# A change to a kernel

A Trainium2 kernel in raw Bass. Each change is traced through the code before it is run; then its result is given, and at the end why.

## The inputs

From the reference program:

~~~python
kernel_name = 'mk_conv_attn_hybrid_d4_conv_nchw512_r4_bdd4ac'
~~~

The reference program's inputs, by name, type and shape:

~~~text
x: float32 [2, 128, 16, 16]
L0_conv_wq: float32 [16, 128]
L0_conv_bq: float32 [16]
L0_conv_wk: float32 [16, 128]
L0_conv_bk: float32 [16]
L0_conv_wv: float32 [128, 128]
L0_conv_bv: float32 [128]
L0_conv_gamma_pos: float32 [1]
L0_conv_gamma_chan: float32 [1]
L0_conv_alpha: float32 [1]
L0_conv_beta: float32 [1]
L1_conv_weight: float32 [128, 128, 3, 3]
L1_conv_bias: float32 [128]
L1_conv_mask_weight: float32 [128]
L1_conv_filter: float32 [128, 1]
L2_attn_W_Q: float32 [128, 128]
L2_attn_b_Q: float32 [128]
L2_attn_W_K: float32 [128, 128]
L2_attn_b_K: float32 [128]
L2_attn_W_V: float32 [128, 128]
L2_attn_b_V: float32 [128]
L2_attn_W_O: float32 [128, 128]
L2_attn_b_O: float32 [128]
L2_ffn_Wr: float32 [8, 128]
L2_ffn_br: float32 [8]
L2_ffn_W1: float32 [8, 128, 256]
L2_ffn_b1: float32 [8, 256]
L2_ffn_W2: float32 [8, 256, 128]
L2_ffn_b2: float32 [8, 128]
L3_attn_l_in_w: float32 [384, 128]
L3_attn_l_in_b: float32 [384]
L3_attn_l_out_w: float32 [128, 128]
L3_attn_l_out_b: float32 [128]
L3_attn_g_in_w: float32 [384, 128]
L3_attn_g_in_b: float32 [384]
L3_attn_g_out_w: float32 [128, 128]
L3_attn_g_out_b: float32 [128]
L3_attn_ffn_w1: float32 [512, 128]
L3_attn_ffn_b1: float32 [512]
L3_attn_ffn_w2: float32 [128, 512]
L3_attn_ffn_b2: float32 [128]
L3_attn_ln1_g: float32 [128]
L3_attn_ln1_b: float32 [128]
L3_attn_ln2_g: float32 [128]
L3_attn_ln2_b: float32 [128]
L3_ffn_gate_w: float32 [128, 16]
L3_ffn_routing_bias: float32 [16]
L3_ffn_w1: float32 [16, 128, 1365]
L3_ffn_w2: float32 [16, 128, 1365]
L3_ffn_w3: float32 [16, 1365, 128]
L3_ffn_sw1: float32 [128, 1365]
L3_ffn_sw2: float32 [128, 1365]
L3_ffn_sw3: float32 [1365, 128]
~~~

## The kernel

This version passes the check below. Parts that the changes do not touch are left out, as marked.

~~~python
from contextlib import ExitStack
import concourse.bass as bass
from concourse import mybir
F32 = mybir.dt.float32
BF16 = mybir.dt.bfloat16
F32R = mybir.dt.float32r
ALU = mybir.AluOpType
ACT = mybir.ActivationFunctionType
AX = mybir.AxisListType
C = 128
B = 2
SIDE = 16
PIX = SIDE * SIDE
N = B * PIX
NT = N // 128
# ... lines 16 to 21 left out
E3, K3, H3 = 16, 4, 1365
HT = -(-H3 // 128)
H_LAST = H3 - (HT - 1) * 128
H_PAD = HT * 128
SLOTS = 128
HALF = SLOTS // 2
BLOCKS = -(-N // HALF)
STREAMS = {(0, 0): (0, 7, 8, 15), (1, 0): (14, 9, 6, 1), (0, 1): (13, 10, 5, 2), (1, 1): (3, 4, 11, 12)}
RUN = E3 // len(STREAMS)
MIN_PAIRS = 7
MAX_PAIRS = 20
NI = MAX_PAIRS + 2
STEPS3 = 2 * NI
ROW_ID, ROW_WEIGHT, ROW_EXPERT, ROW_W = C, C + 1, C + 1 + K3, C + 1 + 2 * K3
GROUPS = [(0, 4), (4, 8), (8, HT)]
# ... lines 37 to 46 left out
L3_COLS = [("g_in", 3 * C), ("l_in", 3 * C), ("g_out", 2 * C), ("l_out", 2 * C), ("ffn1", FF), ("ffn2", FT * C),
           ("g_bq", 2), ("l_bq", 2), ("g_bk", 1), ("l_bk", 1), ("ffn_b1", FT), ("gate", E3)]
ROWS = [("bv", C), ("bV", C), ("bO", C), ("br", E2), ("g_bv", C), ("l_bv", C), ("g_out_b", C), ("l_out_b", C), ("ffn_b2", C), ("ln1_g", C), ("ln1_b", C),
        ("ln2_g", C), ("ln2_b", C), ("routing_bias", E3)]
# ... lines 51 to 91 left out
BESIDE = {"denominators": {3: 0, UNITS_B + 1: 1}, "spread": {4: 0, UNITS_B + 3: 1}, "project": {UNITS_B + 4: 0}}
BESIDE_BANK = {("denominators", 0): 4, ("spread", 0): 4, ("denominators", 1): 5, ("spread", 1): 5, ("denominators", 2): 4,
             ("spread", 2): 0}
# ... lines 95 to 109 left out
def build(nc, x_in, conv_w, taps_w, att_w, experts2_w, b2_w, l3_w, rows_w, sw1_in, sw2_in, sw3_in, w1_in, w2_in, w3_in, sorted_rows, out):
    with ExitStack() as ctx:
        sems = {}
        def sem(name):
            if name not in sems:
                sems[name] = ctx.enter_context(nc.semaphore(name))
            return sems[name]
        def sb(name, shape, dt=F32):
            return ctx.enter_context(nc.sbuf_tensor(name, shape, dt))
# ... lines 119 to 121 left out
        late_room = sb("late_room", [128, LATE])
# ... lines 123 to 138 left out
        bank = [ctx.enter_context(nc.psum_tensor(f"bank{i}", [128, 512], F32)) for i in range(8)]
# ... lines 140 to 154 left out
        def row(name, mid=None):
            a, n = ROW_AT[name]
            r = rows[:, a:a + n]
            return r if mid is None else r.unsqueeze(1).broadcast_to([128, mid, n])
# ... lines 159 to 162 left out
        ones = sb("ones", [128, 128])
# ... lines 164 to 169 left out
        order = sb("order", [128, E3, E3])
        minus_expert = sb("minus_expert", [128, E3])
        before2 = sb("before2", [128, E2, E2])
        stream_at = sb("stream_at", [128, len(STREAMS), RUN])
        blank = sb("blank", [128, ROW_W])
        earlier_bf = sb("earlier_bf", [128, 128], BF16)
        ones_bf = sb("ones_bf", [128, 128], BF16)
        slot_no = sb("slot_no", [128, (BLOCKS + 1) * HALF])
        x0 = room("layers01", [128, B, PIX])
        q0 = room("layers01", [C8, N])
        k0 = room("layers01", [C8, N])
# ... lines 181 to 215 left out
        token_rows = sb("token_rows", [128, NT, ROW_W])
        y = [None if k == LN_END3 else token_rows[:, :, 0:C] if k == LN_FFN3 else sb(f"y{k}", [128, NT, C])
             for k in range(6)]
        yT = [None if k == LN_END3 else sb(f"yT{k}", [128, N]) for k in range(6)]
# ... lines 220 to 224 left out
        nothing = sb("nothing", [1, 1])
# ... lines 226 to 241 left out
        eqT = room("layer2", [128, N])
        rd2 = sb("rd2", [128, NT * HEADS])
        rden2 = room("layer2", [128, NT, HEADS, HD])
        num2 = room("layer2", [128, N])
        heads2 = room("layer2", [128, N])
# ... lines 247 to 254 left out
        comb2T = sb("comb2T", [E2, N])
        ew2 = [room("experts2", [128, EXPERT2_N]) for p in range(STEPS2)]
        h2 = late("early", [128, 4, N])
        q3 = [[room("keys", [128, N]) for half in range(2)] for s in "gl"]
        k3 = [room("keys", [128, N]) for s in "gl"]
# ... lines 260 to 269 left out
        hf3 = room("keys", [128, FT, N])
        lg3 = sb("lg3", [128, NT, E3])
        m3 = sb("m3", [128, NT])
        NS = len(STREAMS)
        e3 = sb("e3", [128, NT, K3])
        s3 = sb("s3", [128, NT])
        lgm3 = sb("lgm3", [128, NT, K3])
        best = sb("best", [128, NT, 8])
        best_at = sb("best_at", [128, NT, 8], mybir.dt.uint32)
        best_no = token_rows[:, :, ROW_EXPERT:ROW_EXPERT + K3]
        same = room("mixture", [128, NT, K3, E3])
# ... lines 281 to 286 stand in the diff
        chosen_no = sb("chosen_no", [128, NT * K3])
        row_base = sb("row_base", [128, NT * K3])
        row_no = sb("row_no", [128, NT * K3], mybir.dt.int32)
        halves = sb("halves", [128, E3])
        keys3 = sb("keys3", [128, E3])
        keys_left = sb("keys_left", [128, E3])
        ranked = sb("ranked", [128, E3])
        placed = room("mixture", [128, E3, E3])
# ... lines 295 to 304 left out
        plan_int = sb("plan_int", [1, 2, 2, NI, 2], mybir.dt.int32)
# ... lines 306 to 309 left out
        w3 = [[sb(f"w3_0{x}", [128, HT, C]) for x in range(2)], [late("late", [128, HT, C]) for x in range(2)]]
        silu = room("mixture", [128, 2, 512])
        hs = room("mixture", [128, 3, N])
        he = room("mixture", [128, 2, HT, SLOTS])
        xe = room("mixture", [128, 2, SLOTS])
        outT = room("mixture", [128, B, PIX])
        slot_rows = sb("slot_rows", [128, 2, ROW_W])
        spread = sb("spread", [128, 2, N], F32R)
# ... lines 318 to 320 left out
        slot_weights = sb("slot_weights", [128, K3])
# ... lines 322 to 324 left out
        def _(sp):
# ... lines 326 to 334 left out
            sp.dma_start(sorted_rows.rearrange("k p w -> p k w"), blank[:].unsqueeze(1).broadcast_to([128, STEPS3, ROW_W]))\
# ... lines 336 to 343 left out
            def load_down(p, x, a3):
                full = (HT - 1) * 128
                sp.dma_start(w3[p][x][:, 0:HT - 1, :], a3[0:full, :].rearrange("(t p) d -> p t d", p=128))\
                    .then_inc(sem(f"down_in{p}{x}"), 16)
                sp.dma_start(w3[p][x][0:H_LAST, HT - 1, :], a3[full:H3, :]).then_inc(sem(f"down_in{p}{x}"), 16)
            load_up(0, 0, sw1_in, sw2_in)
            load_down(0, 0, sw3_in)
            def up_weights(e):
                return (w1_in[bass.ds(e, 1), :, :].rearrange("e c h -> c (e h)"),
                        w2_in[bass.ds(e, 1), :, :].rearrange("e c h -> c (e h)"))
            def down_weights(e):
                return w3_in[bass.ds(e, 1), :, :].rearrange("e h d -> (e h) d")
            def expert(k, x):
                return sp.value_load(plan_int[0:1, 0, x, :, :].rearrange("a i l -> a (i l)")[:, bass.ds(k, 1)],
                                     min_val=0, max_val=E3 - 1)
            def is_other(k, x):
                return sp.value_load(plan_int[0:1, 1, x, :, :].rearrange("a i l -> a (i l)")[:, bass.ds(k, 1)],
                                     min_val=0, max_val=1)
            sp.wait_ge(sem("plan_ready"), 1)
# ... lines 363 to 370 left out
            sp.wait_ge(sem("sb_mm"), HT)
# ... lines 372 to 374 left out
            def load_rows(p, k):
                sp.wait_ge(sem("spread_ready"), k)
                sp.dma_start(slot_rows[:, p, :], sorted_rows[bass.ds(k, 1), :, :].rearrange("k p w -> (k p) w"))\
                    .then_inc(sem(f"rows_in{p}"), 16)
            def load_step(p, k):
# ... lines 380 to 383 left out
                for x in range(2):
                    with sp.If(other[x] > 0):
                        load_up(p, x, *up_weights(e[x]))
                    with sp.If(other[x] < 1):
                        sp.sem_inc(sem(f"up_in{p}{x}"), 32)
                sp.wait_ge(sem("down_mm"), k + 1)
                sp.sem_inc(sem("down_seen"), 1)
                for x in range(2):
                    with sp.If(other[x] > 0):
# ... lines 393 to 398 stand in the diff
                load_step(1, 2 * i)
                load_step(0, 2 * i + 1)
            single = sp.value_load(pairs_int[0:1, 1:2], min_val=0, max_val=1)
            with sp.If(single > 0):
                load_step(1, 2 * n_pairs)
            with sp.If(single < 1):
# ... lines 405 to 409 left out
        def _(pool):
            def select(out, pattern, base, mult, op, fill):
                return nc.gpsimd.affine_select(out=out, in_=out, compare_op=op, fill=fill, base=base, pattern=pattern,
                                               channel_multiplier=mult)
            made = [0]
            def make(ins):
                made[0] += 1
                ins.then_inc(sem("pool_step"), 1)
                pool.wait_ge(sem("pool_step"), made[0])
# ... lines 419 to 422 left out
            nc.gpsimd.memset(ones[:], 1.0).then_inc(sem("ident_made"), 1)
# ... lines 424 to 428 left out
            nc.gpsimd.iota(ramp[:], pattern=[[1, SIDE]], base=1, channel_multiplier=0,
# ... lines 430 to 446 left out
            make(select(edge_band[:], [[-HEADS, EDGE_K]], 2 * WINDOW * HEADS, 1, ALU.is_ge, MASKED))
            make(nc.gpsimd.tensor_copy(ident_bf[:], ident[:]))
            make(nc.gpsimd.memset(earlier_bf[:], 1.0))
            make(select(earlier_bf[:], [[1, 128]], -1, -1, ALU.is_ge, 0.0))
            make(nc.gpsimd.iota(slot_no[:], pattern=[[1, (BLOCKS + 1) * HALF]], base=0, channel_multiplier=0,
                                allow_small_or_imprecise_dtypes=True))
# ... lines 453 to 460 stand in the diff
            make(nc.gpsimd.memset(order[:], 0.0))
            for (x, l), ranks in STREAMS.items():
                for j, r in enumerate(ranks):
                    to = (2 * x + l) * RUN + j
                    make(nc.gpsimd.memset(order[:, to, r:r + 1], 1.0))
            pool.sem_inc(sem("masks_made"), 1)
# ... lines 467 to 470 left out
            make(nc.gpsimd.memset(vg[:], 0.0))
            make(nc.gpsimd.memset(vl[:], 0.0))
            make(nc.gpsimd.memset(vg[:, :, :, HD:HD + 1], 1.0))
            make(nc.gpsimd.memset(vl[:, :, :, HD:HD + 1], 1.0))
            pool.sem_inc(sem("values_made"), 1)
            pool.wait_ge(sem("plan_ready"), 1)
# ... lines 477 to 482 stand in the diff
            for t in range(NT):
                for c in range(K3):
# ... lines 485 to 493 stand in the diff
            tr = nc.tensor.transpose
            def keep_warm(b, products):
                for _ in range(products):
                    mm(bank[b][:, :], ones_bf[:], ones_bf[:].unsqueeze(1).broadcast_to([128, 4, 128]),
                       start=True, stop=True)
            pe.sem_inc(sem("expert2_mm"), CREDIT)
            pe.sem_inc(sem("down_mm"), 1)
            pe.sem_inc(sem("scatter_mm"), 1)
            pe.sem_inc(sem("b3_mm"), len(GROUPS))
# ... lines 503 to 641 left out
                pe.wait_ge(sem("heads2_ready"), t // 2 + 1)
                last = mm(bank[0][:, 128 * t:128 * t + 128], heads2[:, 128 * t:128 * t + 128], ca("WO"),
                          start=True, stop=True)
            last.then_inc(sem("att2_mm"), 1)
            ln_transpose(LN_FFN2, 4, spare=2)
            yt = yT[LN_FFN2]
# ... lines 648 to 654 stand in the diff
            pe.wait_ge(sem("eqT_ready"), 1)
            def hidden2(i, p):
                e = STEPS2 * i + p
                pe.wait_ge(sem(f"ew2_in{p}"), 16 * i + 16)
                pe.wait_ge(sem("h2_ready"), 2 * e + 2)
                for half in range(2):
# ... lines 661 to 711 left out
            def scores(u):
# ... lines 713 to 727 left out
                if kind == "l":
                    for r in range(ROWS4):
                        mm(bank[r][:, 0:2 * n], ident_bf[:], band[:].unsqueeze(1).broadcast_to([128, 2, n]),
# ... lines 731 to 801 left out
            def spread_quotients(n):
                pe.wait_ge(sem("rd3_ready"), n + 1)
                for q in range(4):
                    last = mm(bank[BESIDE_BANK["spread", n]][:, 128 * q:128 * q + 128],
# ... lines 806 to 830 left out
            def beside(u):
# ... lines 832 to 834 left out
                for n in (BESIDE["spread"].get(u),):
# ... lines 836 to 891 left out
                        last = mm(bank[0 if b else 6][:, 128 * t:128 * t + 128], hf3[:, f, token:token + 128],
                                  c3("ffn2")[:, C * f:C * f + C], start=(f == 0 and t == 0),
                                  stop=(f == FT - 1 and t == 1), skip_group_check=True)
                last.then_inc(sem("ffn3_mm"), 1)
            ln_transpose(LN_FFN3, 5, spare=1)
            yt = yT[LN_FFN3]
# ... lines 898 to 904 stand in the diff
                if t == 0:
                    pe.wait_ge(sem("up_in00"), 32)
                mm(bank[t % 2][:, :], w1[0][0][:, 128 * t:128 * t + 128], yt[:], start=True, stop=True)\
                    .then_inc(sem("sa_mm"), 1)
                mm(bank[2 + t % 2][:, :], w2[0][0][:, 128 * t:128 * t + 128], yt[:], start=True, stop=True)\
                    .then_inc(sem("sb_mm"), 1)
            def shared_down(t):
                m = 128 if t < HT - 1 else H_LAST
# ... lines 913 to 917 left out
            def places():
                pe.wait_ge(sem("chosen_ready"), 1)
                flat = chosen_bf[:].rearrange("p t e -> p (t e)")
                mm(bank[6][:, 0:NT * E3], earlier_bf[:], flat, start=True, stop=False, skip_group_check=True)
                for t in range(NT - 1):
                    mm(bank[6][:, E3 * (t + 1):E3 * NT].rearrange("p (t e) -> p t e", e=E3), ones_bf[:],
                       chosen_bf[:, t, :].unsqueeze(1).broadcast_to([128, NT - 1 - t, E3]),
                       start=False, stop=False, skip_group_check=True)
                for t in range(NT):
# ... lines 927 to 932 stand in the diff
            def scatter(p):
                mm(bank[7][:, :], ye_hi[:, p, :], spread[:, p, :], start=False, stop=False, skip_group_check=True)
                return mm(bank[7][:, :], ye_lo[:, p, :], spread[:, p, :], start=False, stop=False, skip_group_check=True)
# ... lines 936 to 948 stand in the diff
            shared_down(HT - 1).then_inc(sem("down_mm"), 1)
            def compute(p, k, uses, last_step=False):
                for x in range(2):
                    count = uses + (p == 0 and x == 0)
                    pe.wait_ge(sem(f"up_in{p}{x}"), 32 * count)
                pe.wait_ge(sem("xe_ready"), k + 1)
                for g, (t0, t1) in enumerate(GROUPS):
                    slot = (3 * (1 - p) + g) % 2
                    pe.wait_ge(sem("he_ready"), 3 * k + g + 1)
                    for w, b, name in ((w1, slot, "a3_mm"), (w2, 2 + slot, "b3_mm")):
                        for t in range(t0, t1):
                            for x in range(2):
                                to = SLOTS * (t - t0) + HALF * x
                                for r in (0, HALF):
                                    last = mm(bank[b][r:r + HALF, to:to + HALF],
                                              w[p][x][:, 128 * t + r:128 * t + r + HALF],
                                              xe[:, p, HALF * x:HALF * x + HALF], start=True, stop=True,
# ... lines 966 to 974 left out
                for t in range(HT):
# ... lines 976 to 978 left out
                    m = 128 if t < HT - 1 else H_LAST
                    for x in range(2):
                        r = HALF * x
                        last = mm(bank[5][r:r + HALF, 0:C], he[0:m, p, t, r:r + HALF], w3[p][x][0:m, t, :],
                                  start=(t == 0), stop=(t == HT - 1), tile_position=(0, r))
                last.then_inc(sem("down_mm"), 1)
            n_pairs = pe.value_load(pairs_int[0:1, 0:1], min_val=MIN_PAIRS, max_val=MAX_PAIRS)
# ... lines 986 to 988 left out
            single = pe.value_load(pairs_int[0:1, 1:2], min_val=0, max_val=1)
            with pe.If(single > 0):
                compute(1, 2 * n_pairs, n_pairs + 1, last_step=True)
                pe.wait_ge(sem("ye_ready"), 2 * n_pairs + 2)
                scatter(1).then_inc(sem("out_mm"), 1)
            with pe.If(single < 1):
                pe.wait_ge(sem("ye_ready"), 2 * n_pairs + 1)
                scatter(0).then_inc(sem("out_mm"), 1)
        @block.scalar
# ... lines 998 to 1005 stand in the diff
            act.wait_ge(sem("conv_in"), 16)
            act.wait_ge(sem("q0_mm"), 1)
            nc.scalar.activation(q0[:], bank[0][0:C8, :], ACT.Identity, bias=cc("bq")[0:C8, :]).then_inc(sem("q0_ready"), 1)
            act.wait_ge(sem("x0T_mm"), 1)
            copy(x0T[:].rearrange("p t c -> p (t c)"), bank[3][:, :]).then_inc(sem("x0T_ready"), 1)
            for b in range(B):
                act.wait_ge(sem("nmax0_ready"), b + 1)
                for t in range(2):
                    nc.scalar.activation(p0[:, b, t, :], bank[4 + b][:, PIX * t:PIX * t + PIX], ACT.Exp,
                                         bias=nmax0[:, b, t:t + 1], accum_out=sum0[:, b, t:t + 1])\
                        .then_inc(sem("exp0"), 1)
            act.wait_ge(sem("minc_ready"), 1)
            for b in range(B):
                nc.scalar.activation(pc[:, b, :], bank[6][:, C * b:C * b + C], ACT.Exp, bias=minc[:, b:b + 1], scale=-1.0,
                                     accum_out=sumc[:, b:b + 1]).then_inc(sem("expc"), 1)
# ... lines 1021 to 1028 stand in the diff
                nc.scalar.activation(nothing[:], ones[0:1, 0:1], func).then_inc(sem("act_prepared"), 1)
                prepared[0] += 1
                act.wait_ge(sem("act_prepared"), prepared[0])
            prepared = [0]
            def deviation(k):
                prepare(ACT.Sqrt)
                act.wait_ge(sem("lmv_ready"), k + 1)
                nc.scalar.activation(lsd[:, k, :], lmv[:, k, :, 1], ACT.Sqrt, bias=eps[:]).then_inc(sem("lsd_ready"), 1)
# ... lines 1037 to 1046 left out
            prepare(ACT.Exp)
            for b in range(B):
                act.wait_ge(sem("knmax_ready"), 1)
                nc.scalar.activation(ek[:, b, :], bank[0][:, PIX * b:PIX * b + PIX], ACT.Exp, bias=knmax[:, b:b + 1],
# ... lines 1051 to 1054 left out
            nc.scalar.activation(eq[:].rearrange("p t c -> p (t c)"), qs[:].rearrange("p g c -> p (g c)"), ACT.Exp)\
# ... lines 1056 to 1063 left out
            nc.scalar.activation(e2[:], lg2[:], ACT.Exp).then_inc(sem("exps_ready"), 1)
# ... lines 1065 to 1078 left out
            prepare(ACT.Exp)
# ... lines 1080 to 1089 left out
            def exps(u):
# ... lines 1091 to 1093 left out
                if kind == "e":
                    act.wait_ge(sem("nmax3_ready"), PART_AT[u] + 1)
                    nc.scalar.activation(p3[0:EDGE, u % 2, 0, 0:EDGE_K], bank[0][0:EDGE, 0:EDGE_K], ACT.Exp,
# ... lines 1097 to 1099 left out
                for r in range(ROWS4):
                    act.wait_ge(sem("nmax3_ready"), PART_AT[u] + r + 1)
                    for half in range(2):
                        last = nc.scalar.activation(p3[:, u % 2, r, m * half:m * half + m],
                                                    bank[r][:, m * half:m * half + m], ACT.Exp,
# ... lines 1105 to 1139 left out
            nc.scalar.activation(e3[:], lgm3[:], ACT.Exp).then_inc(sem("exps_ready"), 1)
            for t in range(HT):
# ... lines 1142 to 1145 left out
            def activate(p, k):
                for g, (t0, t1) in enumerate(GROUPS):
                    slot = (3 * (1 - p) + g) % 2
                    n = SLOTS * (t1 - t0)
# ... lines 1150 to 1158 left out
            n_pairs = act.value_load(pairs_int[0:1, 0:1], min_val=MIN_PAIRS, max_val=MAX_PAIRS)
# ... lines 1160 to 1162 left out
            single = act.value_load(pairs_int[0:1, 1:2], min_val=0, max_val=1)
# ... lines 1164 to 1166 left out
        def _(dve):
            tt = nc.vector.tensor_tensor
            ts = nc.vector.tensor_scalar
            stt = nc.vector.scalar_tensor_tensor
# ... lines 1171 to 1174 left out
            def settle(ins=None):
                if ins is not None:
                    note(ins)
                dve.wait_ge(sem("dve_step"), done[0])
            def flat(x):
                return x.rearrange("p a b -> p (a b)")
            dve.sem_inc(sem("y2_added"), CREDIT)
            dve.sem_inc(sem("he_ready"), CREDIT)
            dve.sem_inc(sem("ye_ready"), 1)
            dve.sem_inc(sem("spread_ready"), 1)
# ... lines 1185 to 1187 left out
            note(stt(mix[:, 2:3], cc("alpha"), 1.0, cc("beta"), ALU.add, ALU.add))
            settle(stt(mask_w[:], cc("filter"), 1.0, cc("mask_weight"), ALU.is_equal, ALU.mult))
            note(ts(mask_w[:], mask_w[:], -2.0 / (SIDE - 1), None, ALU.mult))
            dve.wait_ge(sem("k0_mm"), 1)
            ts(k0[:], bank[1][0:C8, :], cc("bk")[0:C8, :], None, ALU.add).then_inc(sem("k0_ready"), 1)
# ... lines 1193 to 1203 left out
            for b in range(B):
                dve.wait_ge(sem("exp0"), 2 * b + 2)
                settle(nc.vector.reciprocal(sum0[:, b, :], sum0[:, b, :]))
                settle(ts(sum0[:, b, :], sum0[:, b, :], mix[:, 0:1], None, ALU.mult))
                for t in range(2):
                    ts(p0[:, b, t, :], p0[:, b, t, :], sum0[:, b, t:t + 1], None, ALU.mult).then_inc(sem("p0_ready"), 2)
            dve.wait_ge(sem("expc"), B)
            settle(nc.vector.reciprocal(sumc[:], sumc[:]))
            settle(ts(sumc[:], sumc[:], mix[:, 1:2], None, ALU.mult))
            for b in range(B):
                ts(pc[:, b, :], pc[:, b, :], sumc[:, b:b + 1], None, ALU.mult).then_inc(sem("pc_ready"), 1)
            dve.wait_ge(sem("pcT_mm"), 1)
            nc.vector.tensor_copy(flat(pcT[:]), bank[2][:, 0:B * C]).then_inc(sem("pcT_ready"), 1)
            for b in range(B):
                dve.wait_ge(sem("layer0_mm"), b + 1)
                settle(stt(x1[:, b, :], x0[:, b, :], mix[:, 2:3], bank[7 - 4 * b][:, 0:PIX], ALU.mult, ALU.add))
# ... lines 1220 to 1222 left out
            dve.sem_inc(sem("moments_ready"), 1)
# ... lines 1224 to 1234 left out
            settle(tt(weighted[:].rearrange("p k b h -> p (k b) h"), sums[:].rearrange("p k b h -> p (k b) h"),
                      ramp[:].unsqueeze(1).broadcast_to([128, 2 * B, SIDE]), ALU.mult))
            dve.wait_ge(sem("group_mm"), 2)
            ts(gvar[:], bank[1][:, 0:B], EPS, None, ALU.add).then_inc(sem("gvar_ready"), 1)
            settle(nc.vector.tensor_reduce(moment[:], weighted[:], AX.X, ALU.add))
            note(stt(total[:], gm[:], -float(PIX), total[:], ALU.mult, ALU.add))
            note(stt(moment[:], gm[:].unsqueeze(1).broadcast_to([128, 2, B]), -float(SIDE * sum(range(SIDE + 1))),
                     moment[:], ALU.mult, ALU.add))
            dve.wait_ge(sem("gsd_ready"), 1)
            def newton(r, r0, sd, v, tmp):
                settle(nc.vector.reciprocal(r0, sd))
                settle(tt(tmp, r0, r0, ALU.mult))
                settle(stt(tmp, tmp, -0.5, v, ALU.mult, ALU.mult))
                settle(stt(r, tmp, 1.5, r0, ALU.add, ALU.mult))
            dve.wait_ge(sem("gvar_ready"), 1)
            newton(gr[:, 2, :], gr[:, 1, :], gr[:, 0, :], gvar[:], gr[:, 3, :])
            for b in range(B):
                note(ts(gn[:, b, :, :].rearrange("p h w -> p (h w)"), x1[:, b, :], gm[:, b:b + 1], gr[:, 2, b:b + 1],
                        ALU.subtract, ALU.mult))
            r = gr[:, 2, :]
            note(tt(moment[:], moment[:], r.unsqueeze(1).broadcast_to([128, 2, B]), ALU.mult))
            settle(tt(total[:], total[:], r, ALU.mult))
            settle(ts(total[:], total[:], 1e-9, None, ALU.max))
            settle(nc.vector.reciprocal(total[:], total[:]))
            settle(tt(mu[:], moment[:], total[:].unsqueeze(1).broadcast_to([128, 2, B]), ALU.mult))
            settle(ts(mu[:], mu[:], 1.0, float(SIDE), ALU.max, ALU.min))
            settle(ts(mu[:], mu[:], ROUND, ROUND, ALU.add, ALU.subtract))
            d = dist[:].rearrange("p k b h -> p (k b) h")
            settle(tt(d, ramp[:].unsqueeze(1).broadcast_to([128, 2 * B, SIDE]),
                      mu[:].rearrange("p k b -> p (k b)").unsqueeze(2).broadcast_to([128, 2 * B, SIDE]), ALU.subtract))
            settle(stt(d, d, -1.0, d, ALU.mult, ALU.max))
            note(ts(dist[:, 0, :, :], dist[:, 0, :, :], mask_w[:], 1.0, ALU.mult, ALU.add))
            settle(ts(dist[:, 1, :, :], dist[:, 1, :, :], mask_w[:], None, ALU.mult))
            dve.wait_ge(sem("pad_made"), 1)
            for b in range(B):
                settle(tt(mask[:, b, :, :], dist[:, 0, b, :].unsqueeze(2).broadcast_to([128, SIDE, SIDE]),
                          dist[:, 1, b, :].unsqueeze(1).broadcast_to([128, SIDE, SIDE]), ALU.add))
                settle(stt(mask[:, b, :, :], mask[:, b, :, :], -1.0, gn[:, b, :, :], ALU.max, ALU.mult))
                ts(pad[:, b, 1:1 + SIDE, 1:1 + SIDE], mask[:, b, :, :], 0.0, None, ALU.max).then_inc(sem("pad_ready"), 1)
            def add_conv(b):
                dve.wait_ge(sem("conv_mm"), b + 1)
                stt(x2[:, b, :], bank[1 if b else 2][:, 0:PIX], cc("conv_bias"), x1[:, b, :], ALU.add, ALU.add)\
# ... lines 1277 to 1279 left out
            def measure(k, src, tiles, gain=None):
# ... lines 1281 to 1285 left out
                if tiles[-1] == NT - 1:
                    last.then_inc(sem("lmv_ready"), 1)
                    dve.wait_ge(sem("lmv_ready"), k + 1)
                    note(ts(lve[:, k, :], lmv[:, k, :, 1], EPS, None, ALU.add))
                else:
                    settle(last)
                if gain is not None:
                    for t in tiles:
                        note(stt(z3[:, t, :], src(t), lmv[:, k, t, 0:1], gain, ALU.subtract, ALU.mult))
            def normalise(k, src, gain=None, shift=None, out=None, measured=0):
# ... lines 1296 to 1299 left out
                for t in range(NT):
                    if gain is None:
                        ins = ts(y[k][:, t, :], src(t), lmv[:, k, t, 0:1], lr[:, k, t:t + 1], ALU.subtract, ALU.mult)
                    else:
                        ins = stt((y[k] if out is None else out)[:, t, :], z3[:, t, :], lr[:, k, t:t + 1], shift(t),
# ... lines 1305 to 1322 left out
            ts(knmax[:], kmax[:], -1.0, None, ALU.mult).then_inc(sem("knmax_ready"), 1)
            settle(ts(kq[:], kmax[:], ca("bK"), ca("bQ"), ALU.add, ALU.add))
            dve.wait_ge(sem("ident_made"), 1)
            for b in range(B):
                ts(kqb[:, b, :], ones[:], kq[:, b:b + 1], None, ALU.mult).then_inc(sem("kqb_ready"), 1)
# ... lines 1328 to 1331 left out
            tt(qs[:], bank[1][:, :].rearrange("p (g c) -> p g c", c=HD),
               qmax[:].unsqueeze(2).broadcast_to([128, NT * HEADS, HD]), ALU.subtract).then_inc(sem("qs_ready"), 1)
# ... lines 1334 to 1337 left out
            for b in range(B):
                last = ts(ksum[:, b, :], head_mask[:], sek[:, b:b + 1], None, ALU.mult)
            last.then_inc(sem("kv_ready"), 1)
            dve.wait_ge(sem("kv_mm"), 1)
            tt(kv[:], bank[5][:, 0:B * C].rearrange("p (b c) -> p b c", b=B),
               head_block[:].unsqueeze(1).broadcast_to([128, B, C]), ALU.mult).then_inc(sem("kv_ready"), 1)
# ... lines 1344 to 1347 left out
            nc.vector.tensor_copy(rden2[:].rearrange("p t h c -> p (t h) c"),
                                  rd2[:].unsqueeze(2).broadcast_to([128, NT * HEADS, HD])).then_inc(sem("rden2_ready"), 1)
# ... lines 1350 to 1357 left out
            def logits(lg, b, n, bias, m):
                settle(tt(lg[:], bank[b][:, 0:NT * n].rearrange("p (t e) -> p t e", e=n), row(bias, NT), ALU.add))
                settle(nc.vector.tensor_reduce(m[:], lg[:], AX.X, ALU.max))
                return tt(lg[:], lg[:], m[:].unsqueeze(2).broadcast_to([128, NT, n]), ALU.subtract)
            def tiles(x, n):
                return x.rearrange("p (t e) f -> p t e f", t=NT)
            def compare(x, cmp, n):
                other = x[:].unsqueeze(2).broadcast_to([128, NT, n, n])
                own = x[:].unsqueeze(3).broadcast_to([128, NT, n, n])
                note(tt(tiles(cmp[:, 0, :, :], n), other, own, ALU.is_gt))
                settle(tt(tiles(cmp[:, 1, :, :], n), other, own, ALU.is_equal))
            def precede(cmp, earlier, n):
                settle(tt(tiles(cmp[:, 1, :, :], n), tiles(cmp[:, 1, :, :], n),
                          earlier[:].unsqueeze(1).broadcast_to([128, NT, n, n]), ALU.mult))
# ... lines 1372 to 1378 stand in the diff
            settle(nc.vector.reciprocal(s2[:], s2[:]))
            settle(tt(pr2[:], e2[:], s2[:].unsqueeze(2).broadcast_to([128, NT, E2]), ALU.mult))
            compare(pr2, cmp2, E2)
            precede(cmp2, before2, E2)
            rank(rank2, cmp2)
            stt(comb2[:], rank2[:], 2.0, pr2[:], ALU.is_lt, ALU.mult).then_inc(sem("comb2_ready"), 1)
            dve.wait_ge(sem("comb2_ready"), 1)
            nc.vector.tensor_copy(t4[:], t3[:]).then_inc(sem("t4_added"), 1)
            for part in (spread, ye_hi, ye_lo):
                note(ts(part[:, 0, :], slot_no[:, 0:part.shape[2]], 0.0, None, ALU.mult))
            with dve.Fori(0, E2 // STEPS2) as i:
                for p in range(STEPS2):
# ... lines 1391 to 1393 left out
                    for t in range(NT):
                        last = stt(t4[:, t, :], bank[2 + p % 2][:, 128 * t:128 * t + 128],
                                   comb2[:, t, bass.ds(e, 1)], t4[:, t, :], ALU.mult, ALU.add)
                    last.then_inc(sem("t4_added"), 1)
                    dve.wait_ge(sem("t4_added"), e + 2)
                    dve.sem_inc(sem("y2_added"), 1)
# ... lines 1400 to 1404 left out
            def keys(s):
                dve.wait_ge(sem("k3_mm"), s + 1)
                ts(k3[s][:], bank[5 + 2 * s][:, :], c3("gl"[s] + "_bk"), HD ** -0.5, ALU.add, ALU.mult)\
# ... lines 1408 to 1410 left out
            ts(q3[0][1][:], bank[4][:, :], pair_mask[:, 1:2], c3("g_bq")[:, 1:2], ALU.mult, ALU.add).then_inc(sem("q3_odd"), 1)
            keys(1)
            def values(dst, src, side, n):
                bias = row(side + "_bv").rearrange("p (h c) -> p h c", h=HEADS)
                return tt(dst, src.rearrange("p (t h c) -> p t h c", t=n, h=HEADS),
                          bias.unsqueeze(1).broadcast_to([128, n, HEADS, HD]), ALU.add)
# ... lines 1417 to 1419 left out
            def edge_queries():
                dve.wait_ge(sem("q3_ready"), 3)
                edge = WINDOWS[1][1]
                for half in range(2):
                    for b in range(B):
                        at = b * PIX + edge
                        last = tt(q_edge[:, b, :, :].rearrange("p q (r l) -> p q r l", l=2)[:, :, :, half],
                                  q3[1][half][:, at:at + EDGE_Q].unsqueeze(2).broadcast_to([128, EDGE_Q, HEADS // 2]),
                                  head_mask[:].rearrange("p (r l) -> p r l", l=2)[:, :, half].unsqueeze(1)
                                  .broadcast_to([128, EDGE_Q, HEADS // 2]), ALU.mult)
# ... lines 1430 to 1454 left out
            def invert(n):
# ... lines 1456 to 1459 left out
                nc.vector.tensor_copy(rd3_wide[:].rearrange("p q j c -> p (q j) c"),
                                      rd3[:].unsqueeze(2).broadcast_to([128, 16, 32])).then_inc(sem("rd3_ready"), 1)
            def divide(n):
                dve.wait_ge(sem("spread3_mm"), n + 1)
                tt(ob3[:, n // 2, n % 2, :, :].rearrange("p h q -> p (h q)"), bank[BESIDE_BANK["spread", n]][:, :],
                   o3[:, n % 2, :], ALU.mult).then_inc(sem("ob3_ready"), 1)
            def last_invert(half):
# ... lines 1467 to 1470 left out
                nc.vector.tensor_copy(rd3_wide[:, 2 * half:2 * half + 2, :, :].rearrange("p q j c -> p (q j) c"),
                                      rd3[:, cols].unsqueeze(2).broadcast_to([128, 8, 32])).then_inc(sem("rd3_ready"), 1)
# ... lines 1473 to 1498 left out
            for u, (kind, _, _) in enumerate(UNITS):
# ... lines 1500 to 1507 left out
                if u == 0:
                    dve.wait_ge(sem("values_made"), 1)
# ... lines 1510 to 1528 left out
            settle(tt(u3[:], y[LN_MID3][:], row("ffn_b2", NT), ALU.add))
            note(tt(t4[:], t4[:], row("ln2_b", NT), ALU.add))
            for b in range(B):
                own = u3[:, 2 * b:2 * b + 2, :]
                dve.wait_ge(sem("ffn3_mm"), b + 1)
                settle(tt(flat(own), bank[0 if b else 6][:, 0:PIX], flat(own), ALU.add))
                if b == 0:
# ... lines 1536 to 1542 stand in the diff
            settle()
            tt(lgm3[:], best[:, :, 0:K3], best[:, :, 0:1].broadcast_to([128, NT, K3]), ALU.subtract)\
                .then_inc(sem("logits_ready"), 1)
            def choose_experts():
                for t in range(NT):
                    note(nc.vector.max_index(best_at[:, t, :], best[:, t, :], lg3[:, t, :]))
                settle()
                settle(nc.vector.tensor_copy(best_no, best_at[:, :, 0:K3]))
                note(nc.vector.tensor_copy(chosen_no[:].rearrange("p (t c) -> p t c", c=K3), best_at[:, :, 0:K3]))
                settle(tt(same[:], slot_no[:, 0:E3].unsqueeze(1).unsqueeze(1).broadcast_to([128, NT, K3, E3]),
                          best_no.unsqueeze(3).broadcast_to([128, NT, K3, E3]), ALU.is_equal))
                settle(nc.vector.tensor_reduce(chosen[:], same[:].rearrange("p t c e -> p t e c"), AX.X, ALU.add))
                nc.vector.tensor_copy(chosen_bf[:], chosen[:]).then_inc(sem("chosen_ready"), 1)
            def shared(t):
                dve.wait_ge(sem("sb_mm"), t + 1)
                dve.wait_ge(sem("s_silu"), t + 1)
                if t >= 3:
                    dve.wait_ge(sem("shared_down"), t - 2)
                tt(hs[:, t % 3, :], bank[2 + t % 2][:, :], silu[:, t % 2, :], ALU.mult).then_inc(sem("hs_ready"), 1)
            def weigh():
                dve.wait_ge(sem("exps_ready"), 2)
                settle(nc.vector.tensor_reduce(s3[:], e3[:], AX.X, ALU.add))
                settle(nc.vector.reciprocal(s3[:], s3[:]))
                note(tt(token_rows[:, :, ROW_WEIGHT:ROW_WEIGHT + K3], e3[:],
                        s3[:].unsqueeze(2).broadcast_to([128, NT, K3]), ALU.mult))
            def find_places():
# ... lines 1569 to 1577 stand in the diff
                settle(tt(in_run[:], chosen_no[:].unsqueeze(2).broadcast_to([128, NT * K3, NS * RUN]),
                          flat(run_expert[:]).unsqueeze(1).broadcast_to([128, NT * K3, NS * RUN]), ALU.is_equal))
                settle(tt(in_run[:], in_run[:], flat(run_base[:]).unsqueeze(1).broadcast_to([128, NT * K3, NS * RUN]),
                          ALU.mult))
                settle(nc.vector.tensor_reduce(row_base[:], in_run[:], AX.X, ALU.add))
                tt(row_no[:], row_base[:], flat(place[:]), ALU.add).then_inc(sem("row_no_ready"), 1)
            def rank_experts():
                dve.wait_ge(sem("places_mm"), 1)
                settle(ts(halves[:], bank[6][:, E3 * NT:E3 * NT + E3], 1.0 / HALF, (HALF - 1) / (2.0 * HALF), ALU.mult, ALU.add))
                settle(ts(halves[:], halves[:], ROUND, ROUND, ALU.add, ALU.subtract))
                settle(stt(keys3[:], halves[:], float(E3), minus_expert[:], ALU.mult, ALU.add))
                settle(nc.vector.max(ranked[:, 0:8], keys3[:]))
                settle(nc.vector.match_replace(keys_left[:], ranked[:, 0:8], keys3[:], -float(2 * E3)))
                settle(nc.vector.max(ranked[:, 8:E3], keys_left[:]))
                settle(tt(placed[:], order[:], ranked[:].unsqueeze(1).broadcast_to([128, E3, E3]), ALU.mult))
                settle(nc.vector.tensor_reduce(run_key[:], placed[:], AX.X, ALU.add))
            def lay_runs():
                n, k = flat(run_halves[:]), flat(run_expert[:])
                settle(ts(n, run_key[:], 1.0 / E3, (E3 - 1) / (2.0 * E3), ALU.mult, ALU.add))
                settle(ts(n, n, ROUND, ROUND, ALU.add, ALU.subtract))
                note(stt(k, n, float(E3), run_key[:], ALU.mult, ALU.subtract))
# ... lines 1599 to 1603 left out
                settle(tt(reach[:], slot_no[:, 0:NI].unsqueeze(1).unsqueeze(3).broadcast_to([128, NS, NI, RUN - 1]),
                          run_end[:, :, 0:RUN - 1].unsqueeze(2).broadcast_to([128, NS, NI, RUN - 1]), ALU.is_ge))
# ... lines 1606 to 1609 left out
            def plan_experts():
                settle(tt(moved[:], reach[:], run_next[:].unsqueeze(2).broadcast_to([128, NS, NI, RUN - 1]), ALU.mult))
                settle(nc.vector.tensor_reduce(past[:], moved[:], AX.X, ALU.add))
                settle(tt(by_stream(0), streams(past[:]), streams(run_expert[:, :, 0:1]).broadcast_to([128, 2, 2, NI]),
                          ALU.add))
                settle(tt(plan[:, 1, :, 1:NI, :], plan[:, 0, :, 1:NI, :], plan[:, 0, :, 0:NI - 1, :], ALU.not_equal))
                settle(nc.vector.tensor_copy(plan_int[:].rearrange("p q x i l -> p (q x i l)"),
                                             plan[0:1, :, :, :, :].rearrange("p q x i l -> p (q x i l)")))
                dve.sem_inc(sem("plan_ready"), 1)
            def count_pairs():
                for x in range(2):
                    part = slice(HALF * x, HALF * x + HALF)
                    note(nc.vector.tensor_copy(slot_expert[part, :], plan[part, 0, x, :, :].rearrange("p i l -> p (i l)")))
                settle(tt(longest[:], run_end[:, 0:2, RUN - 1], run_end[:, 2:4, RUN - 1], ALU.max))
                note(stt(pairs[:, 0:1], longest[:, 0:1], -1.0, longest[:, 1:2], ALU.add, ALU.max))
                settle(tt(pairs[:, 1:2], longest[:, 0:1], longest[:, 1:2], ALU.is_gt))
                settle(nc.vector.tensor_copy(pairs_int[:], pairs[0:1, :]))
                dve.sem_inc(sem("pairs_ready"), 1)
            def copy_tokens(p, k, first=False):
                dve.wait_ge(sem("xe_mm"), k + 1)
                if not first:
                    dve.wait_ge(sem("ye_ready"), k)
                nc.vector.tensor_copy(xe[:, p, :], bank[4][:, 0:SLOTS])
                stt(slot_weights[:], slot_rows[:, p, ROW_EXPERT:ROW_EXPERT + K3], slot_expert[:, bass.ds(k, 1)],
                    slot_rows[:, p, ROW_WEIGHT:ROW_WEIGHT + K3], ALU.is_equal, ALU.mult,
# ... lines 1635 to 1641 stand in the diff
                for g, (t0, t1) in enumerate(GROUPS):
                    slot = (3 * (1 - p) + g) % 2
                    n = SLOTS * (t1 - t0)
                    dve.wait_ge(sem("b3_mm"), len(GROUPS) + 3 * k + g + 1)
                    dve.wait_ge(sem("silu_ready"), 3 * k + g + 1)
                    tt(he[:, p, t0:t1, :].rearrange("p t s -> p (t s)"), bank[2 + slot][:, 0:n], silu[:, slot, 0:n],
                       ALU.mult).then_inc(sem("he_ready"), 1)
# ... lines 1649 to 1653 left out
                stt(ye_lo[:, p, :], bank[5][:, 0:C], slot_weight[:, p:p + 1], ye_hi[:, p, :], ALU.mult, ALU.subtract)\
# ... lines 1655 to 1658 left out
            shared(0)
            rank_experts()
            shared(1)
            lay_runs()
            shared(2)
            plan_experts()
            find_places()
            shared(3)
# ... lines 1667 to 1674 stand in the diff
                multiply(1, 2 * i)
                multiply(0, 2 * i + 1)
            single = dve.value_load(pairs_int[0:1, 1:2], min_val=0, max_val=1)
            with dve.If(single > 0):
                multiply(1, 2 * n_pairs, last_step=True)
            dve.wait_ge(sem("out_mm"), 1)
            nc.vector.tensor_copy(flat(outT[:]), bank[7][:, :]).then_inc(sem("out_ready"), 1)
def launch_arrays(inputs):
# ... lines 1683 to 1692 left out
    def scalar(v):
        return np.broadcast_to(v.reshape(1, 1), (128, 1))
# ... lines 1695 to 1741 left out
def kernel(**inputs):
# ... lines 1743 to 1749 left out
    sorted_rows = nc.dram_tensor("sorted_rows", (STEPS3, SLOTS, ROW_W), F32, kind="Internal").ap()
    build(nc, *args, sorted_rows, out)
    got = run_bass_kernel_spmd(nc, [arrays], core_ids=[0])
    return got.results[0]["out"].reshape(B, C, SIDE, SIDE)
~~~

## The check

Each version is built for the chip and then run in the instruction-level simulator with its race detector on. The run must end, and the outputs must be finite and agree with the reference within bounds. A version can fail by a data race, a semaphore race, a deadlock, NaN or inf, wrong values, a read of memory that it has not written, or a refusal by the build. The simulator fills memory that was never written with NaN and refuses most reads of bytes that still belong to an earlier tile. The race detector takes semaphore waits and drains, with what follows from them, as order. Queue order serves between TensorE's matmuls and transposes, except in the row-tile case below; on another engine it does not order a compute instruction's write after an earlier compute instruction's read, whatever the distance. It also counts as data races, when nothing orders them, two engines on one PSUM bank and 32-partition quadrant, reads included; two matmuls from different row tiles of one tiling mode into one bank and quadrant; and two Pool instructions in which different Q7 cores both read or both write the same 16 partitions, the cores being counted from each operand's start partition. A wait on an engine's compute instruction covers its earlier compute instructions. Most reads of SBUF or PSUM bytes last written under another tensor's name are refused, padding included.

## Change 1, to the kernel above

~~~diff
--- before.py
+++ after.py
@@ -281,6 +281,8 @@
         chosen = sb("chosen", [128, NT, E3])
         chosen_bf = sb("chosen_bf", [128, NT, E3], BF16)
         place = sb("place", [128, NT, K3])
+        place_of = sb("place_of", [128, NT, E3])
+        pick = sb("pick", [128, 2, NT, SLOTS])
         place_blocks = sb("place_blocks", [128, NT, K3])
         run_base = sb("run_base", [128, NS, RUN])
         in_run = room("mixture", [128, NT * K3, NS * RUN])
@@ -393,6 +395,7 @@
                         load_down(p, x, down_weights(e[x]))
                     with sp.If(other[x] < 1):
                         sp.sem_inc(sem(f"down_in{p}{x}"), 32)
+            sp.wait_ge(sem("rows_sorted"), 16 * NT * K3)
             sp.wait_ge(sem("pairs_ready"), 1)
             n_pairs = sp.value_load(pairs_int[0:1, 0:1], min_val=MIN_PAIRS, max_val=MAX_PAIRS)
             with sp.Fori(1, n_pairs) as i:
@@ -453,8 +456,7 @@
             make(nc.gpsimd.iota(minus_expert[:], pattern=[[-1, E3]], base=0, channel_multiplier=0,
                                 allow_small_or_imprecise_dtypes=True))
             make(nc.gpsimd.memset(blank[:], 0.0))
-            make(nc.gpsimd.memset(blank[:, ROW_ID:ROW_ID + 1], -1.0))
-            make(nc.gpsimd.iota(token_rows[:, :, ROW_ID:ROW_ID + 1], pattern=[[128, NT], [0, 1]], base=0,
+            make(nc.gpsimd.iota(token_rows[:, :, ROW_ID:ROW_ID + 1], pattern=[[128, NT], [0, 1]], base=1,
                                 channel_multiplier=1, allow_small_or_imprecise_dtypes=True))
             make(nc.gpsimd.iota(stream_at[:], pattern=[[HALF, 2], [SLOTS, 2], [0, RUN]], base=0, channel_multiplier=0,
                                 allow_small_or_imprecise_dtypes=True))
@@ -477,6 +479,7 @@
             for x in range(2):
                 make(nc.gpsimd.memset(w1[1][x][:, H3:H_PAD], 0.0))
                 make(nc.gpsimd.memset(w2[1][x][:, H3:H_PAD], 0.0))
+            pool.sem_inc(sem("values_made"), 1)
             pool.wait_ge(sem("rows_blank"), 16)
             pool.wait_ge(sem("row_no_ready"), 1)
             every_row = sorted_rows.rearrange("k p w -> (k p) w")
@@ -485,9 +488,6 @@
                     at = t * K3 + c
                     nc.gpsimd.indirect_dma_start(every_row, bass.IndirectOffsetOnAxis(ap=row_no[:, at:at + 1], axis=0),
                                                  token_rows[:, t, :], None).then_inc(sem("rows_sorted"), 16)
-            pool.wait_ge(sem("rows_sorted"), 16 * NT * K3)
-            for k in range(2):
-                nc.gpsimd.dma_start(slot_rows[:, 1 - k, :], sorted_rows[k, :, :]).then_inc(sem("first_rows_in"), 16)
         @block.tensor
         def _(pe):
             mm = nc.tensor.matmul
@@ -648,7 +648,7 @@
             for t in range(NT):
                 wait_turned(LN_FFN2, t // 2)
                 last = mm(bank[1][:, E2 * t:E2 * t + E2], yt[:, 128 * t:128 * t + 128], ca("Wr"), start=True, stop=True)
-            last.then_inc(sem("route2_mm"), 1)
+            last.then_inc(sem("route_mm"), 1)
             pe.wait_ge(sem("heads2_ready"), B)
             wait_turned(LN_FFN2, B - 1)
             pe.wait_ge(sem("kv_ready"), 2)
@@ -898,7 +898,7 @@
             for t in range(NT):
                 wait_turned(LN_FFN3, t // 2)
                 last = mm(bank[4][:, E3 * t:E3 * t + E3], yt[:, 128 * t:128 * t + 128], c3("gate"), start=True, stop=True)
-            last.then_inc(sem("route3_mm"), 1)
+            last.then_inc(sem("route_mm"), 1)
             def shared_up(t):
                 if t >= 2:
                     pe.wait_ge(sem("hs_ready"), t - 1)
@@ -927,6 +927,12 @@
                     last = mm(bank[6][:, E3 * NT:E3 * NT + E3], ones_bf[:], chosen_bf[:, t, :],
                               start=False, stop=(t == NT - 1), skip_group_check=True)
                 last.then_inc(sem("places_mm"), 1)
+            def gather_first(k):
+                pe.wait_ge(sem("pick_ready"), 2 * k + 2)
+                for t in range(NT):
+                    last = mm(bank[5 + k][:, 0:ROW_W], pick[:, k, t, :], token_rows[:, t, :], start=(t == 0),
+                              stop=(t == NT - 1))
+                last.then_inc(sem("first_rows_mm"), 1)
             def turn_rows(p, k, uses):
                 pe.wait_ge(sem(f"rows_in{p}"), 16 * uses)
                 tr(bank[4][:, 0:SLOTS], slot_rows[:, p, 0:C], ident[:]).then_inc(sem("xe_mm"), 1)
@@ -936,13 +942,17 @@
             for t in range(HT):
                 shared_up(t)
                 if t == 1:
+                    places()
                     for q in range(NT):
                         mm(bank[7][:, 128 * q:128 * q + 128], t5[:, q, :], ident[:], start=(q == 0), stop=False,
                            skip_group_check=True)
-                    places()
+                if t == HT - 1:
+                    for k in range(2):
+                        gather_first(k)
                 if t >= 1:
                     shared_down(t - 1).then_inc(sem("shared_down"), 1)
-            pe.wait_ge(sem("first_rows_in"), 32)
+            pe.wait_ge(sem("values_made"), 2)
+            pe.wait_ge(sem("first_rows_in"), 2)
             for p in range(2):
                 pe.sem_inc(sem(f"rows_in{p}"), 16)
             turn_rows(1, 0, 1)
@@ -998,8 +1008,8 @@
         def _(act):
             nc.scalar.dma_start(conv[:], conv_w).then_inc(sem("conv_in"), 16)
             act.wait_ge(sem("ident_made"), 1)
-            nc.scalar.activation(nothing[:], ones[0:1, 0:1], ACT.Exp).then_inc(sem("exp_loaded"), 1)
-            act.wait_ge(sem("exp_loaded"), 1)
+            nc.scalar.activation(nothing[:], ones[0:1, 0:1], ACT.Exp).then_inc(sem("table_loaded"), 1)
+            act.wait_ge(sem("table_loaded"), 1)
             act.sem_inc(sem("h2_ready"), 2 * CREDIT)
             def copy(dst, src):
                 return nc.scalar.activation(dst, src, ACT.Copy)
@@ -1021,8 +1031,8 @@
             for b in range(B):
                 act.wait_ge(sem("p0T_mm"), b + 1)
                 copy(p0T[:, b, :, :].rearrange("p t n -> p (t n)"), bank[b][:, :]).then_inc(sem("p0T_ready"), 1)
-            nc.scalar.activation(nothing[:], ones[0:1, 0:1], ACT.Sqrt).then_inc(sem("act_prepared0"), 1)
-            act.wait_ge(sem("act_prepared0"), 1)
+            nc.scalar.activation(nothing[:], ones[0:1, 0:1], ACT.Sqrt).then_inc(sem("table_loaded"), 1)
+            act.wait_ge(sem("table_loaded"), 2)
             act.wait_ge(sem("gvar_ready"), 1)
             nc.scalar.activation(gr[:, 0, :], gvar[:], ACT.Sqrt).then_inc(sem("gsd_ready"), 1)
             def prepare(func):
@@ -1372,7 +1382,7 @@
                 settle(tt(cmp[:, 0, :, :], cmp[:, 0, :, :], cmp[:, 1, :, :], ALU.add))
             def rank(out, cmp):
                 settle(nc.vector.tensor_reduce(out[:].rearrange("p t e -> p (t e)"), cmp[:, 0, :, :], AX.X, ALU.add))
-            dve.wait_ge(sem("route2_mm"), 1)
+            dve.wait_ge(sem("route_mm"), 1)
             logits(lg2, 1, E2, "br", m2).then_inc(sem("logits_ready"), 1)
             dve.wait_ge(sem("exps_ready"), 1)
             settle(nc.vector.tensor_reduce(s2[:], e2[:], AX.X, ALU.add))
@@ -1536,7 +1546,7 @@
                     measure(LN_END3, tiles_of(u3), range(NT // B), gain=row("ln2_g"))
             normalise(LN_END3, tiles_of(u3), gain=row("ln2_g"), shift=lambda t: t4[:, t, :], out=t5, measured=NT // B)
             normalise(LN_FFN3, tiles_of(t5))
-            dve.wait_ge(sem("route3_mm"), 1)
+            dve.wait_ge(sem("route_mm"), 2)
             settle(tt(lg3[:], bank[4][:, 0:NT * E3].rearrange("p (t e) -> p t e", e=E3), row("routing_bias", NT), ALU.add))
             for t in range(NT):
                 note(nc.vector.max(best[:, t, :], lg3[:, t, :]))
@@ -1569,9 +1579,19 @@
                 settle(tt(same[:], same[:], bank[6][:, 0:NT * E3].rearrange("p (t e) -> p t e", e=E3).unsqueeze(2)
                           .broadcast_to([128, NT, K3, E3]), ALU.mult))
                 settle(nc.vector.tensor_reduce(place[:], same[:], AX.X, ALU.add))
+                settle(stt(place_of[:], bank[6][:, 0:NT * E3].rearrange("p (t e) -> p t e", e=E3), 1.0, chosen[:],
+                           ALU.add, ALU.mult))
+                settle(ts(place_of[:], place_of[:], -1.0, None, ALU.add))
                 settle(ts(place_blocks[:], place[:], 1.0 / HALF, (1 - HALF) / (2.0 * HALF), ALU.mult, ALU.add))
                 settle(ts(place_blocks[:], place_blocks[:], ROUND, ROUND, ALU.add, ALU.subtract))
                 note(stt(place[:], place_blocks[:], float(2 * SLOTS - HALF), place[:], ALU.mult, ALU.add))
+            def choose_first(k, x):
+                e = dve.value_load(plan_int[0:1, 0, x, 0, k:k + 1], min_val=0, max_val=E3 - 1)
+                tt(pick[:, k, :, HALF * x:HALF * x + HALF], slot_no[:, 0:HALF].unsqueeze(1).broadcast_to([128, NT, HALF]),
+                   place_of[:, :, bass.ds(e, 1)].broadcast_to([128, NT, HALF]), ALU.is_equal).then_inc(sem("pick_ready"), 1)
+            def copy_first(k):
+                dve.wait_ge(sem("first_rows_mm"), k + 1)
+                nc.vector.tensor_copy(slot_rows[:, 1 - k, :], bank[5 + k][:, 0:ROW_W]).then_inc(sem("first_rows_in"), 1)
             def find_rows():
                 settle(tt(run_base[:], run_end[:], run_halves[:], ALU.subtract))
                 settle(stt(run_base[:], run_base[:], float(2 * SLOTS), stream_at[:], ALU.mult, ALU.add))
@@ -1635,7 +1655,7 @@
                     accum_out=slot_weight[:, p:p + 1]).then_inc(sem("xe_ready"), 1)
             def spread_slots(p, k):
                 dve.wait_ge(sem("scatter_mm"), k + 1)
-                ts(spread[:, p, :], slot_no[:, 0:N], slot_rows[:, p, ROW_ID:ROW_ID + 1], None, ALU.is_equal)\
+                ts(spread[:, p, :], slot_no[:, 1:N + 1], slot_rows[:, p, ROW_ID:ROW_ID + 1], None, ALU.is_equal)\
                     .then_inc(sem("spread_ready"), 1)
             def multiply(p, k, last_step=False):
                 dve.wait_ge(sem("down_mm"), k + 1)
@@ -1667,8 +1687,14 @@
             find_rows()
             shared(4)
             count_pairs()
-            for t in range(5, HT):
-                shared(t)
+            for k in range(2):
+                for x in range(2):
+                    shared(5 + 2 * k + x)
+                    choose_first(k, x)
+            shared(9)
+            for k in range(2):
+                copy_first(k)
+            shared(10)
             copy_tokens(1, 0, first=True)
             n_pairs = dve.value_load(pairs_int[0:1, 0:1], min_val=MIN_PAIRS, max_val=MAX_PAIRS)
             with dve.Fori(0, n_pairs) as i:
~~~

### Trace

1. Hunks, in the diff's order.
- New SBUF `place_of` [128,4,16] and `pick` [128,2,4,128], both F32.
- SP waits `rows_sorted` >= 256.
- `blank` loses its -1 id; the `token_rows` id iota has base 1.
- Pool adds a second `values_made` increment, and loses the `rows_sorted` wait and two DMAs into `slot_rows`.
- `route2_mm` and `route3_mm` become `route_mm`.
- PE gains `gather_first`, in banks 5 and 6.
- `places()` moves before the `t5` products; the gathers sit at t = 10; the waits become `values_made` 2 and `first_rows_in` 2.
- ACT's table semaphores merge into `table_loaded`.
- DVE gains the `place_of` arithmetic, `choose_first` and `copy_first`.
- `spread_slots` compares with `slot_no[:, 1:N + 1]`.
- The shared tail is unrolled.

2. Space and size. `pick` adds 2*4*128*4 = 4096 bytes and `place_of` 4*16*4 = 256 bytes per partition. The total cannot be formed, because the room sizes are left out. `slot_no` has (8+1)*64 = 576 columns, and the slice ends at 513. In bounds.

3. Ids. The token at tile t, partition p has id 1+128t+p, from 1 to 512. Column j of the slice holds j+1, so token 0 matches column 0 and token 511 matches column 511. A blank row has id 0, which matches nothing in 1..512. The dropped -1 is therefore not needed.

4. Does `place_of` hold the right number? `earlier_bf` keeps columns greater than the partition, so bank 6 holds an exclusive count, plus earlier tiles. `(count + 1) * chosen - 1` gives the place if chosen and -1 otherwise. One PSUM input and one SBUF input are legal for VectorE. `places_mm` was awaited in `rank_experts`, called before `find_places`, and each new write is settled before the next use.

5. Does `pick` select the rows that the sorted buffer would hold? `plan_int[0:1, 0, x, 0, k]` is i=0, l=k, the flat index k of `(i l)` for k=0,1. At i=0 the chosen expert is the first of its run with nonzero halves, since `reach` is 0 >= run_end. Its run_base is 0, so its block 0 begins at stream_at = 64x+128l, which is step l, half x. Places 0..63 of block 0 go there, and `slot_no[:, 0:64]` equals exactly those. If all runs are empty, the last expert is named, all its entries are -1, and the zero rows equal the blank rows. A later block has place >= 64 and matches nothing. The values agree.

6. The matmul: stationary `pick[:, k, t, :]` is 128 tokens by 128 slots, moving is `token_rows[:, t, :]` with 128+1+8 = 137 columns. Both are F32 and fit one bank. Each slot has at most one 1.0 over four tiles, so ids and expert numbers survive. Could a column of `token_rows` be unwritten? Columns 0:128 are y[LN_FFN3]; the id comes from Pool before `values_made` 1, which DVE awaited at u == 0; the experts and weights come from DVE. The calls before `shared(0)` are left out, but `weigh` is not called in the printed ones that follow, and PE awaits later DVE instructions. Order holds.

7. Does `choose_first` read a stale plan? `plan_experts` settles the `plan_int` copy before its `sem_inc`, and `value_load` is later on DVE. The range 0..15 holds. The `pick` writes of each k total two increments, so PE waits 2 and then 4.

8. Deadlock, with HT = 11. PE at t=10: `shared_up(10)` needs `hs_ready` 9, given by `shared(8)`. Then `gather_first(0)` needs `pick_ready` 2 and `gather_first(1)` needs 4; the fourth follows `shared(8)` on DVE. `shared(8)` needs `shared_down` 6, made at PE t=6, and `sb_mm` 9, made at t=8. `shared(9)` needs `sb_mm` 10 and `shared_down` 7, both made before the gather. `copy_first` needs `first_rows_mm` 1 and 2, with PE waiting on nothing later. `shared(10)` needs `sb_mm` 11 and `shared_down` 8. Then PE's `shared_down(9)` and `shared_down(10)` proceed. First trip: `shared(5)` needs `shared_down` 3, made at t=3. No cycle.

9. Banks. Bank 5 last served `ln_transpose(LN_FFN3, 5, spare=1)`, and `wait_turned` precedes the gate products. Bank 6 was read by `rank_experts` and `find_places`, both settled before any `pick_ready`. `copy_first(0)` reads bank 5 while PE writes bank 6, then 7: different banks. The first expert product into bank 5 comes after `first_rows_in` 2. Does `start=True` in bank 6 harm an open sum? The places sums are consumed, and per the Trainium skill's PSUM page the clearing is limited to that bank and its quadrants. Group check: the places group gives columns 0:64 no `stop=True` of their own, all under `skip_group_check`; ffn3 did likewise with bank 0 columns before plain `start=True` products in `shared_up`. Harmless.

10. `places()` before the `t5` products: both need earlier DVE results, and `chosen_ready` comes before `shared(0)` on DVE. Bank 7's start stays on q == 0, before `shared_down(0)`. Closed.

11. Removed waits. Pool's DMAs implied `first_rows_in` came after the w1[1]/w2[1] pad memsets. `values_made` 2 now carries that; each `make` waits completion before the `sem_inc`. DVE's wait is for 1, ordered before the second increment through `plan_ready`. The other loss is ordering the scatter before SP's reads: SP waits for 16*4*4 = 256, the full count. The Trainium skill's DMA page warns that partial counts of a shared semaphore prove nothing; only the total is used here.

12. `slot_rows` is now written by DVE. PE's transpose waits for 2. DVE's own readers in `copy_tokens` and `spread_slots` follow `xe_mm`, which follows `first_rows_in`. The same-engine read therefore has a semaphore chain. SP's reload for k=2 waits `spread_ready` 2, that is after `spread_slots(1, 0)`.

13. Merged names: `route_mm` goes 1 then 2 from PE alone, with DVE waiting 1 then 2. `table_loaded` is incremented and awaited on ACT alone. Neither wait can be met by another increment.

14. Weighing: no fault was found. The riskiest new access is PE's overwrite of bank 6, closed by `pe.wait_ge(sem("pick_ready"), 2 * k + 2)` behind the settled reads. The remaining doubt is the unseen space total. The forecast is a pass.

Verdict before the run: it passes the check (chance of passing: 85 in 100).

### Result

The version passed the check. It also gave the right result on a Trainium2 chip.

## Why change 1 passed

A near version failed with a data race:

~~~text
RaceCondition: Single-core race (core 0)
READ(late_room) without proper synchronization with prior op WRITE(late_room) which is Pool instruction #65, but this READ is only synchronized with Pool instructions through #64.
Prior Instruction I-762 :  PL Memset wait:S[plan_ready]>=1 out=[dt.float32@late_room_set+1365:[[8704, 128], [1, 43]]] mode=Const constant=0  update:S[pool_step]++1
Current Instruction I-2015 :  PE Matmult out=[dt.float32@bank0_set+33024:[[512, 64], [1, 64]]] in=[dt.float32@shared_room_set+6888:[[13312, 128], [1, 64]], dt.float32@late_room_set+1344:[[8704, 128], [1, 64]]] start_tensor_calc=True stop_tensor_calc=True tile_size=(128, 64) tile_position=(0, 64) 
~~~

From that version to this one:

~~~diff
--- before.py
+++ after.py
@@ -480,4 +480,5 @@
                 make(nc.gpsimd.memset(w1[1][x][:, H3:H_PAD], 0.0))
                 make(nc.gpsimd.memset(w2[1][x][:, H3:H_PAD], 0.0))
+            pool.sem_inc(sem("values_made"), 1)
             pool.wait_ge(sem("rows_blank"), 16)
             pool.wait_ge(sem("row_no_ready"), 1)
@@ -951,4 +952,5 @@
                 if t >= 1:
                     shared_down(t - 1).then_inc(sem("shared_down"), 1)
+            pe.wait_ge(sem("values_made"), 2)
             pe.wait_ge(sem("first_rows_in"), 2)
             for p in range(2):
~~~

The place most easily broken is an order that no line stated. `make(nc.gpsimd.memset(w1[1][x][:, H3:H_PAD], 0.0))` and its `w2` twin write columns 1365 to 1407. The first `compute(1, 0)` reads them. In the kernel before the change, PE waited for `first_rows_in` 32 from two Pool DMAs issued after those completed memsets, so that wait also covered the pads. Now `first_rows_in` comes from DVE's `copy_first`, whose chain does not contain the memsets.

The near version shows this. I-762 is Pool's memset at `late_room` offset 1365, 43 columns, Pool #65. I-2015 is a PE product reading 64 columns from 1344, which is 128*10+64. Its output in bank 0 at partition 64, column 256 fits t=10, r=64, x=0 of group (8, 11). PE was ordered only through Pool #64.

The two differing lines close it. Each `make` waits for its memset to complete, then `pool.sem_inc(sem("values_made"), 1)` raises the count to 2, and `pe.wait_ge(sem("values_made"), 2)` stands before the first expert step. The same increment follows all four memsets, so it covers both x and both weights. The deciding rule, that a cross-engine read needs a semaphore chain from the write, comes from the message and from the check's rules. The Trainium skill's overview page agrees that engines meet only through semaphores.

The trace in hindsight. The forecast was right. Step 11 decided it: it found that the removed DMAs had carried the order of the pad memsets, and that `values_made` 2 now carries it. The near run confirms this. Step 14 named PE's overwrite of bank 6 as the riskiest access, while the near run shows the pads as the narrow place. Steps 2, 6, 9 and 10 leaned partly on left-out lines: the space total, the call of `weigh`, `wait_turned`, and the calls before `shared(0)`. The pass settles the space doubt and, for the simulated run, the orders; the chip run separately gave the right result.

To carry over. When a change moves the producer of a semaphore to another engine, list every earlier write of the old producer that the wait also covered, such as padding memsets, and find for each the wait that now orders it before its reader.
